# A change to a kernel

A Trainium2 kernel in raw Bass. Each change is traced through the code before it is run; then its result is given, and at the end why.

## The inputs

From the reference program:

~~~python
kernel_name = 'mk_gps_d2_gnn_r16_a771d1'
~~~

The reference program's inputs, by name, type and shape:

~~~text
x: float32 [625, 1024]
src: int32 [20000]
dst: int32 [20000]
edge_type_8: int32 [20000]
L0_gnn_weight: float32 [8, 1024, 1024]
L0_gnn_root: float32 [1024, 1024]
L0_gnn_bias: float32 [1024]
L0_gnn_w_gate: float32 [2048, 1024]
L0_gnn_b_gate: float32 [1024]
L0_mix_Wq: float32 [1024, 1024]
L0_mix_bq: float32 [1024]
L0_mix_Wk: float32 [1024, 1024]
L0_mix_bk: float32 [1024]
L0_mix_Wv: float32 [1024, 1024]
L0_mix_bv: float32 [1024]
L0_mix_Wo: float32 [1024, 1024]
L0_mix_bo: float32 [1024]
L0_ffn_q_nw: float32 [255, 1024]
L0_ffn_q_nb: float32 [255]
L0_ffn_q_w1: float32 [256, 1024, 16]
L0_ffn_q_b1: float32 [256, 16]
L0_ffn_q_w2: float32 [256, 16, 1024]
L0_ffn_q_b2: float32 [256, 1024]
L0_ffn_k_nw: float32 [255, 1024]
L0_ffn_k_nb: float32 [255]
L0_ffn_k_w1: float32 [256, 1024, 16]
L0_ffn_k_b1: float32 [256, 16]
L0_ffn_k_w2: float32 [256, 16, 1024]
L0_ffn_k_b2: float32 [256, 1024]
L0_ffn_v_nw: float32 [255, 1024]
L0_ffn_v_nb: float32 [255]
L0_ffn_v_w1: float32 [256, 1024, 16]
L0_ffn_v_b1: float32 [256, 16]
L0_ffn_v_w2: float32 [256, 16, 1024]
L0_ffn_v_b2: float32 [256, 1024]
L0_ffn_f_nw: float32 [255, 1024]
L0_ffn_f_nb: float32 [255]
L0_ffn_f_w1: float32 [256, 1024, 16]
L0_ffn_f_b1: float32 [256, 16]
L0_ffn_f_w2: float32 [256, 16, 1024]
L0_ffn_f_b2: float32 [256, 1024]
L1_gnn_W: float32 [1024, 1024]
L1_gnn_b: float32 [1024]
L1_mix_Wq: float32 [1024, 1024]
L1_mix_bq: float32 [1024]
L1_mix_Wk: float32 [1024, 1024]
L1_mix_bk: float32 [1024]
L1_mix_Wv: float32 [1024, 1024]
L1_mix_bv: float32 [1024]
L1_mix_Wo: float32 [1024, 1024]
L1_mix_bo: float32 [1024]
L1_ffn_index_b: int32 [128]
L1_ffn_index_t: int32 [128]
L1_ffn_sw1: float32 [512, 1024]
L1_ffn_sb1: float32 [512]
L1_ffn_sw2: float32 [512, 1024]
L1_ffn_sb2: float32 [512]
L1_ffn_sw3: float32 [1024, 512]
L1_ffn_sb3: float32 [1024]
L1_ffn_s_ln_g: float32 [512]
L1_ffn_s_ln_b: float32 [512]
L1_ffn_sg_w: float32 [1, 1024]
L1_ffn_sg_b: float32 [1]
L1_ffn_eg_w: float32 [8, 1024]
L1_ffn_eg_b: float32 [8]
L1_ffn_exp_bias: float32 [8]
L1_ffn_ew1: float32 [8, 512, 1024]
L1_ffn_eb1: float32 [8, 512]
L1_ffn_ew2: float32 [8, 512, 1024]
L1_ffn_eb2: float32 [8, 512]
L1_ffn_ew3: float32 [8, 1024, 512]
L1_ffn_eb3: float32 [8, 1024]
L1_ffn_sel_ln_g: float32 [512]
L1_ffn_sel_ln_b: float32 [512]
~~~

## The kernel

This version passes the check below. Parts that the changes do not touch are left out, as marked.

~~~python
from contextlib import ExitStack
import numpy as np
import concourse.bass as bass
from concourse import mybir
F32 = mybir.dt.float32
BF16 = mybir.dt.bfloat16
F32R = mybir.dt.float32r
I32 = mybir.dt.int32
U32 = mybir.dt.uint32
U16 = mybir.dt.uint16
F16 = mybir.dt.float16
ALU = mybir.AluOpType
# ... lines 13 to 15 left out
T = 125
NT = N // T
HC = 313
NC2 = 2 * HC
D = 1024
P = 128
KC = D // P
R = 8
E = 20000
# ... lines 25 to 35 left out
RUNS = {"q": [(0, 9), (9, STEPS)], "k": [(0, STEPS)], "v": [(0, STEPS)], "f": [(0, STEPS)]}
# ... lines 37 to 47 left out
EXACT = 4096
HEAVY = E // (EXACT + 1)
REGION = NT * HC
# ... lines 51 to 69 left out
def step_jobs(f, part):
    first, last = RUNS[f][part]
    return [(f"steps_{f}{part}", 2 * (last - first))]
# ... lines 73 to 86 left out
    at = BESIDE.index((name, m))
    return range(at * PACKS // len(BESIDE), (at + 1) * PACKS // len(BESIDE))
AT, SLOT, JOB = {}, [], {}
def _job(name, i, slot):
    AT[name, i] = len(SLOT)
# ... lines 92 to 94 left out
for _name, _n in ([(f"ln0_back{_t}", 1) for _t in range(NT)] + [("gate_x", 8)] + mix_jobs(0) + [("root", m) for m in range(ROOTS, 8)]
                  + [(f"{k}{r}", n) for r in range(R) for k, n in (("cnt", 1), ("agg", 8), ("rel", 8))]
# ... lines 97 to 112 left out
    for _i in [_n] if _name == "root" else range(_n):
# ... lines 114 to 121 left out
        if (_name, _i) in (("gate_x", 1), ("rel0", 1)):
            _job("sums" if _name == "gate_x" else "heavy", 0, _next)
# ... lines 124 to 130 left out
def output_job(f, step):
    for part, (first, last) in enumerate(RUNS[f]):
        if first <= step < last:
            return JOB[f"steps_{f}{part}"] + min(2 * (step - first) + 2, 2 * (last - first) - 1)
# ... lines 135 to 165 left out
def gps_kernel(nc, x_tok, xT, wts, tree_w, tree_b2, tree_tab, edges, cols, mix_rows, tree, ident_rows, gate_cols, gate_rows, eb12, eb3,
               sel_rows, idx_rows, idx_cols, out, chunks, n_pieces):
    piece_total = sum(n_pieces.values()) + 4 * 2 * STEPS
    dense_first = n_pieces["first"] + n_pieces["nodes_f"] + 4 * 2 * STEPS
    ctx = ExitStack()
    with ctx:
        at_byte = {}
        def sb(name, shape, dt=F32):
            at_byte[name] = (nc.sbuf_base + 31) // 32 * 32
            return ctx.enter_context(nc.sbuf_tensor(name, shape, dt))
        def rounded_view(name, of, n, skip=0):
            return nc.alloc_sbuf_tensor_at(name, [P, n], F32R, offset=at_byte[of] + 4 * skip)
        def sem(name):
            return ctx.enter_context(nc.semaphore(name))
        x_dram, res_dram, xn_dram = (nc.dram_tensor(n, (P, KC, NC2), F32).ap()
                                     for n in ("x_spill", "residual_spill", "xn_spill"))
        rows_dram = nc.dram_tensor("rows_xn", (N, D), F32).ap()
        out_dram = {f: nc.dram_tensor(f"sorted_out_{f}", (NT * P, D), F32).ap() for f in "qkvf"}
        big = sb("big", [P, 7, 5120])
        ring = [sb(f"ring{i}", [P, 1024]) for i in range(RING)]
        asum_wide = sb("asum", [P, NT * NC2 + 2])
        asum = asum_wide[:, 0:NT * NC2].rearrange("p (t n) -> p t n", t=NT)
# ... lines 188 to 198 left out
        iota_n = sb("iota_n", [P, NC2])
# ... lines 200 to 212 left out
        counts = area[0:T, 0:BUCKETS * HC].bitcast(U16)
# ... lines 214 to 234 left out
        pack_out = [asum_flat[0:T, 1990 + HC * u:1990 + HC * (u + 1)].bitcast(BF16) for u in range(2)]
        iota_h = asum_flat[:, 2616:2616 + HC].bitcast(F16)
        no_record = asum_flat[:, 1990:1990 + 2 * slots]
        tri_p = tmp_b[:, 0:P]
        rel = asum[0:T, :, :]
        all_counts = counts[:, 0:NT * NC2]
        def parts_view(name, high, low):
            return [rounded_view(f"{name}_{n}", "big", KC * NC2 + 2, 5120 * b)[:]
                    for n, b in (("high", high), ("low", low))]
        def blocks_of(part):
            return part[:, 0:KC * NC2].rearrange("p (k n) -> p k n", k=KC)
        high_slot = [rounded_view(f"high_{t}", t, 1024)[:] for t in ("tmp_a", "tmp_b")]
        dense_slot = {(b, i): rounded_view(f"dense_{b}_{i}", "big", 1024, 5120 * b + 1024 * i)[:]
                      for b in (2, 5) for i in range(5)}
        front_slot = [rounded_view(f"front_{i}", "big", 1024, 5120 * 4 + at)[:] for i, at in enumerate(
# ... lines 250 to 265 left out
            return dense_slot[5, IN_TURN.index((name, m)) % AHEAD]
        low_slot = [rounded_view(f"low_{i}", f"ring{i}", 1024)[:] for i in range(RING)]
        mean_parts = parts_view("mean", 0, 1)
        u_parts = parts_view("u", 6, 2)
        sums_parts = parts_view("sums", 4, 3)
# ... lines 271 to 280 stand in the diff
                     rounded_view("bias_rows1", "asum", 2 * D, 1040)[0:2, :]]
        bias_signs = [rounded_view("bias_signs0", "big", P, 5120 * 4 + 6 * D)[0:2, :],
                      rounded_view("bias_signs1", "tree_sb", P)[0:2, :]]
        heavy_raw = area[0:HEAVY, 12960:12960 + HC]
        heavy_high = rounded_view("heavy_high", "big", NC2, 5120 * 4 + 13280)[0:HEAVY, :]
        heavy_low = rounded_view("heavy_low", "big", NC2 + 2, 5120 * 4 + 13920)[0:HEAVY, :]
        heavy_row = area[0:HEAVY, 14560:14560 + NC2]
# ... lines 288 to 290 left out
        heavy_key = heavy_cols[0:T, 16:16 + NT * HEAVY].rearrange("p (t j) -> p t j", t=NT)
        heavy_found = heavy_cols[0:HEAVY, 40:40 + HEAVY]
        heavy_own, heavy_here = (heavy_cols[0:HEAVY, 48 + i:49 + i] for i in range(2))
        heavy_int = heavy_cols[0:HEAVY, 52:55].bitcast(I32)
        heavy_parts = heavy_cols[0:HEAVY, 56:58]
        heavy_f = heavy_cols[0:HEAVY, 64:64 + R]
        heavy_i = heavy_cols[0:HEAVY, 80:80 + R].bitcast(I32)
        xn_rows_dram = nc.dram_tensor("xn_rows_spill", (P, NT, D), F32).ap()
        gate_dram = nc.dram_tensor("gate_spill", (P, KC, NC2), F32).ap()
        cnt_dram = nc.dram_tensor("counts_spill", (T, (R - 1) * NT, HC), F32).ap()
# ... lines 301 to 304 left out
        def pair(j, rows=P):
            return halves(ps[SLOT[j]][0:rows, :])[:, :, 0:HC]
        piece_in = [sem(f"piece_in{i}") for i in range(RING)]
        pieces_used = sem("pieces_used")
        product_ready = sem("product_ready")
# ... lines 310 to 353 left out
        ids_ready = sem("ids_ready")
        keys_ready = sem("keys_ready")
        heavy_found_ready = sem("heavy_found_ready")
        heavy_x_in = sem("heavy_x_in")
        heavy_x_ready = sem("heavy_x_ready")
# ... lines 359 to 364 stand in the diff
        front_x_low = sem("front_x_low")
        front_high = sem("front_high")
        front_low = sem("front_low")
        dense_high = sem("dense_high")
# ... lines 369 to 399 left out
        x_heavy = shared[0:HEAVY, :]
        x_heavy_round = rounded_view("x_heavy_round", "hid_plan_heads", D)[0:HEAVY, :]
# ... lines 402 to 411 left out
        perm = {f: route_part(f, 3 * NC2, NT * HC)[0:T].bitcast(BF16).rearrange("p (t n) -> p t n", t=NT)
                for f in "qkv"}
        id_cols = {f: route_part(f, 3 * NC2 + NT * HC, 8)[0:T].bitcast(BF16)[:, 0:3 * NT].rearrange(
# ... lines 415 to 428 left out
        y_high = rounded_view("y_high", "big", 5120, 5120 * 3)[0:T, :].rearrange("p (t d) -> p t d", t=NT)
        y_low = rounded_view("y_low", "big", 5120, 5120 * 2)[0:T, :].rearrange("p (t d) -> p t d", t=NT)
        perm_f = rounded_view("perm_f", "big", NT * (NC2 + 2), 5120 * 6 + 1640)[0:T, :].rearrange(
# ... lines 432 to 466 left out
        adjT = asum[0:T, :, :]
# ... lines 468 to 476 left out
        eb_rows = rounded_view("eb_rows", "asum", 2 * HID, 1024)[0:2 * EXPERTS, :]
        eb_signs = rounded_view("eb_signs", "asum", EXPERTS * P, 2048)[0:2 * EXPERTS, :]
# ... lines 479 to 499 left out
        def _(sp):
# ... lines 501 to 503 left out
            for dst, src in ((col[:], cols), (tree_sb[:], tree)):
                sp.dma_start(dst, src).then_inc(consts_in, 16)
            n = [0]
            def load_piece(src, turn=0):
# ... lines 508 to 510 left out
                sp.dma_start(ring[at % RING][:], src).then_inc(piece_in[at % RING], 16)
# ... lines 512 to 526 left out
            def load_tree(fi):
# ... lines 528 to 534 left out
                for first, last in RUNS["qkvf"[fi]]:
                    turns = turns_of((first, last))
# ... lines 537 to 542 left out
                    for step in range(first + turns * UNROLL, last):
                        if step + 1 < last:
# ... lines 545 to 551 left out
            load_run(n_pieces["first"] + n_pieces["nodes_f"], n_pieces["last"])
# ... lines 553 to 557 left out
        def _(pool):
            pool.iota(iota_n[:], [[1, NC2]], base=0, channel_multiplier=0,
# ... lines 560 to 581 left out
            for name, m in BESIDE:
                for n in packs_beside(name, m):
                    if n % SHARE == SHARE - 1:
                        continue
                    if n >= 3:
                        pool.wait_ge(product_ready, AT["pack", n - 3] + 1)
                    for c in range(2):
                        ins = pool.tensor_scalar(src_hot[n % 3][:, c, :], iota_n[:, 0:T],
                                                 sorted_rec[:, 2 * n + c, 0:1], None, ALU.is_equal)
                    ins.then_inc(sources_ready, 1)
                if (name, m) == ("root", ROOTS):
                    pool.wait_ge(xn_rows_spilled, 16)
                    pool.wait_ge(product_ready, AT["o0", KC - 1] + 1)
                    pool.dma_start(rows_of_slot(3), xn_rows_dram).then_inc(xn_rows_back, 16)
            pool.wait_ge(pack_added, packs)
            pool.iota(heavy_id, [[1, NT]], base=1, channel_multiplier=R * NT,
# ... lines 598 to 603 stand in the diff
                pool.indirect_dma_start(
                    heavy_raw, None, cnt_dram.rearrange("p b n -> (p b) n"),
                    bass.IndirectOffsetOnAxis(ap=heavy_i[:, r:r + 1].bitcast(U32), axis=0)
                ).then_inc(heavy_raw_in, 16)
            for n in range((R + 1) * KC):
# ... lines 609 to 612 left out
                if r == 0 and m >= 3:
                    t = m - 3
                    pool.wait_ge(product_ready, AT["agg0", KC - 1] + 1)
                    pool.wait_ge(x_high_ready, t + 1)
                    pool.tensor_tensor(x_low[:, t, :], tok(3)[:, t, :], x_high[:, t, :].bitcast(F32),
                                       ALU.subtract).then_inc(x_low_ready, 1)
                if n == 5:
                    pool.wait_ge(heavy_found_ready, 1)
                    pool.wait_ge(counts_stored, 16)
                    pool.indirect_dma_start(
# ... lines 623 to 630 stand in the diff
                    pool.dma_start(area[0:T, at:at + REGION].rearrange("p (t n) -> p t n", t=NT),
                                   cnt_dram[:, NT * (r + 3):NT * (r + 4), :]).then_inc(counts_back, 16)
            def weights_low(name, m):
                pool.wait_ge(dense_high, HIGH_ORDER.index((name, m)) + 1)
# ... lines 635 to 641 left out
            def ranks_hot(f):
                pool.wait_ge(operands_ready, stage(f"rank_{f}"))
                for t in range(NT):
                    ins = pool.tensor_scalar(perm[f][:, t, :], iota_n[0:T, :], rank_f[f][:, t:t + 1], None,
# ... lines 646 to 728 left out
            pool.wait_ge(product_ready, AT["o1", KC - 1] + 1)
            for dst, src in pick_loads:
                pool.dma_start(dst, src).then_inc(picks_in, 16)
# ... lines 732 to 735 left out
            for dst, src in moe_loads:
                pool.dma_start(dst, src).then_inc(rows_in, 16)
        @block.tensor
        def _(pe):
# ... lines 740 to 742 left out
            def mm(o, lhsT, rhs, start, stop, inc=None):
                ins = pe.matmul(o, lhsT, rhs, start=start, stop=stop)
                if inc is not None:
                    ins.then_inc(inc, 1)
                elif held[0]:
                    ins.then_inc(pieces_used, held[0])
                    held[0] = 0
                return ins
# ... lines 751 to 762 left out
            def feature_major(lhs_rhs, between=()):
                acc = begin(job.n + len(between))
                last = len(lhs_rhs) - 1
                for k, (lhsT, rhs) in enumerate(lhs_rhs):
                    for n in between[len(between) * k // KC:len(between) * (k + 1) // KC]:
                        count_pack(n)
                    for h in range(2):
                        mm(acc[0:lhsT.free_size(), 512 * h:512 * h + HC], lhsT,
                           rhs[:, HC * h:HC * (h + 1)], k == 0, k == last,
                           product_ready if (k, h) == (last, 1) else None)
                job.next()
            def count_pack(n):
                assert job.n == AT["pack", n]
# ... lines 776 to 778 left out
                for c in range(2):
                    for h in range(2):
                        ins = pe.matmul(acc[0:T, 512 * h:512 * h + HC], src_hot[n % 3][:, c, :],
                                        dst_hot[n % 2][:, c, HC * h:HC * (h + 1)], start=c == 0,
# ... lines 783 to 789 left out
            def split_rows(high, parts, wait, of_input=None, between=()):
# ... lines 791 to 795 left out
                for k in range(KC):
# ... lines 797 to 800 left out
                    for w, part in ((high, 0), (high, 1), (low, 0)):
                        for h in range(2):
                            at = NC2 * k + HC * h
                            mm(acc[:, 512 * h:512 * h + HC + 1], w[:, P * k:P * (k + 1)],
                               parts[part][:, at:at + HC + 1], (k, w is high, part) == (0, True, 0),
# ... lines 806 to 818 left out
            def dense_tokens(name, layer, bias):
                high, low = normed_parts if layer else mean_parts
                for t in range(NT):
                    acc = begin()
                    for k in range(KC):
# ... lines 824 to 830 left out
                        of = high_of(name, k)
                        for i, (part, w) in enumerate(((high, of), (high, low_slot[k]), (low, of))):
                            for h in range(2):
                                mm(acc[0:T, 512 * h:512 * h + 512], part[:, at:at + T],
# ... lines 835 to 840 left out
            def bias_product(acc, layer, bias):
                for h in range(2):
                    at = D * bias + 512 * h
                    mm(acc[0:T, 512 * h:512 * h + 512], bias_signs[layer][:, 0:T],
# ... lines 845 to 858 left out
            def square_sums(sq, kc):
                acc = begin()
                for k in range(kc):
                    pe.wait_ge(squares_ready, squares.next())
                    for h in range(2):
                        mm(acc[:, 512 * h:512 * h + HC], ones[:], sq[:, k, HC * h:HC * (h + 1)],
                           k == 0, k == kc - 1, product_ready if (k, h) == (kc - 1, 1) else None)
                job.next()
            def rows_of(src, t):
                acc = begin()
                for k in range(KC):
                    ins = pe.transpose(acc[0:T, P * k:P * (k + 1)], src[:, k, T * t:T * (t + 1)], ident[:])
# ... lines 871 to 879 left out
            def norm(name, src, b):
                for t in range(3):
                    rows_of(src, t)
                for t in range(NT):
                    await_one(pe, JOB[f"{name}_in{t}"])
                    turn_back(b, t)
                    if t + 3 < NT:
                        rows_of(src, t + 3)
# ... lines 888 to 903 left out
            def mix(layer):
# ... lines 905 to 908 left out
                for hp in range(KC):
                    acc = begin()
                    for t in range(NT):
                        mm(acc[:, 0:P], keys[:, t, P * hp:P * (hp + 1)], values[:, t, P * hp:P * (hp + 1)],
# ... lines 913 to 915 left out
                for hp in range(KC):
                    for t in range(NT):
                        mm(acc[:, 2 * hp:2 * hp + 2], keys[:, t, P * hp:P * (hp + 1)], ones[0:T, 0:2],
# ... lines 919 to 939 left out
                    for m in range(KC):
                        dense_rows("o1", m, heads_parts, None if m else lambda k: pe.wait_ge(heads_low, k + 1))
            mix(0)
            for m in range(ROOTS, KC):
# ... lines 944 to 959 stand in the diff
                if r == 0:
                    feature_major([(ones[0:T, :], rel[:, t, :]) for t in range(NT)])
# ... lines 962 to 976 stand in the diff
                               lambda: pe.wait_ge(low_ready, r * KC + m + 1))
                    if (r, m) == (0, 1):
                        pe.wait_ge(keys_ready, 1)
                        acc = begin()
                        for t in range(NT):
                            at = T * t if t < 4 else 512
                            mm(acc[0:HEAVY, at:at + T], heavy_key[:, t, :], ident[0:T, 0:T], True, True,
                               product_ready if t == NT - 1 else None)
                        job.next()
            for m in range(KC):
                split_rows(high_slot[m % 2], u_parts, lambda: pe.wait_ge(low_ready, R * KC + m + 1),
# ... lines 988 to 996 left out
            def route_keys(f):
# ... lines 998 to 1001 left out
                for t in range(NT):
                    for lt in range(2):
                        mm(acc[0:T, t:t + 1], mask[f][:, lt, T * t:T * (t + 1)], leaf_wide[:, lt, 0:1],
# ... lines 1005 to 1007 left out
                mm(acc[:, 0:1], tri, cnt[:, 0:1], True, True)
                mm(acc[:, 1:2], ones[:], cnt[:, 0:1], True, False)
                mm(acc[:, 1:2], tri, cnt[:, 1:2], False, True)
                for lt in range(2):
                    mm(acc[0:GROUPS, 512:513], below[:, lt, :], cnt[:, lt:lt + 1], lt == 0, lt == 1,
                       product_ready if lt else None)
                job.next()
            def route_order(f):
                if f == "f":
                    pe.wait_ge(operands_ready, stage("passed_f"))
                    acc = begin()
                    for s in range(NT):
                        for lt in range(2):
                            mm(acc[0:T, s:s + 1], passed[f][:, lt, T * s:T * (s + 1)], ones_bf[:, 0:1],
                               lt == 0, lt == 1, product_ready if (s, lt) == (NT - 1, 1) else None)
                else:
                    pe.wait_ge(perm_ready, "qkv".index(f) + 1)
                    acc = begin()
                    for s in range(NT):
                        for t in range(NT):
                            mm(acc[0:T, 3 * s:3 * s + 3], perm[f][:, t, T * s:T * (s + 1)], id_cols[f][:, t, :],
# ... lines 1029 to 1033 left out
                mm(acc[0:1, 0:STEPS], ones[0:GROUPS - 1, 0:1], over[f], True, True, product_ready)
# ... lines 1035 to 1038 left out
            def tree_steps(f, part=0):
                fi = "qkvf".index(f)
                first, last = RUNS[f][part]
                turns = turns_of((first, last))
                def hidden(step):
# ... lines 1044 to 1046 left out
                    for k in range(KC):
                        mm(acc[:, 0:T], w[:, P * k:P * (k + 1)], B4[:, k, bass.ds(tile * T, T)],
# ... lines 1049 to 1051 left out
                def output(parity, behind):
                    n = job.n - behind
# ... lines 1054 to 1056 left out
                    for h in range(2):
                        mm(acc[0:T, 512 * h:512 * h + 512], hid[:, 2 + parity, :],
# ... lines 1059 to 1061 left out
                if part == 0:
# ... lines 1063 to 1073 left out
                for step in range(first + turns * UNROLL, last):
                    if step + 1 < last:
                        hidden(step + 1)
                    output(step % 2, 2 if step + 1 < last else 1 if step == first else 2)
# ... lines 1078 to 1087 left out
            for t in range(NT):
                acc = begin()
                for s in range(NT):
                    at = T * s if s < 4 else 512
                    ins = pe.transpose(acc[0:T, at:at + T], asum[0:T, s, T * t:T * (t + 1)],
# ... lines 1093 to 1105 left out
            for s in range(NT):
                for t in range(NT):
                    mm(acc[0:T, 2 * s:2 * s + 2], perm["k"][:, t, T * s:T * (s + 1)], rv_cols[:, t, :],
# ... lines 1109 to 1143 left out
            for m in range(KC):
                acc = begin()
                for t in range(NT):
                    for part in (y_high, y_low):
                        for h in range(2):
                            mm(acc[:, 512 * h:512 * h + HC + 1], part[:, t, P * m:P * (m + 1)],
                               perm_f[:, t, HC * h:HC * h + HC + 1], (t, part is y_high) == (0, True),
                               t == NT - 1 and part is y_low,
                               product_ready if t == NT - 1 and part is y_low and h else None)
# ... lines 1153 to 1178 left out
            for k in range(KC):
                for t in range(NT):
                    mm(acc[:, P * k:P * (k + 1)], tok(4)[:, t, P * k:P * (k + 1)], hot_tok[:, t, :],
# ... lines 1182 to 1187 left out
            for k in range(KC):
                mm(acc[:, 0:9], moe_x[:, k, :], gate_w[:, k, :], k == 0, k == KC - 1,
                   product_ready if k == KC - 1 else None)
            job.next()
            def expert_hidden(e):
                for a in range(2):
                    acc = begin()
                    for k in range(KC):
                        if k % 2 == 0:
                            w = next_piece()
                        mm(acc[:, 0:512], moe_x[:, k, :], w[:, 512 * (k % 2):512 * (k % 2) + 512],
# ... lines 1199 to 1201 left out
                    mm(acc[:, 0:512], eb_signs[:, e * P:(e + 1) * P], eb_rows[:, HID * a:HID * (a + 1)],
# ... lines 1203 to 1255 left out
        def _(act):
# ... lines 1257 to 1262 left out
            def squares(src, sq, kc):
                for k in range(kc):
                    act.wait_ge(to_scalar, told.next())
                    act.activation(sq[:, k, :], src[:, k, :], ACT.Square).then_inc(squares_ready, 1)
# ... lines 1267 to 1271 left out
            def low_exp(j, shape_of, i, held_by, **bias):
# ... lines 1273 to 1276 left out
                if bias:
                    act.activation(t, halves(p[:])[:, :, 0:HC], ACT.Relu, scale=-1.0, **bias)
# ... lines 1279 to 1323 left out
            def front_rounded(name, m):
# ... lines 1325 to 1338 left out
                elif name == "root" and m < ROOTS:
                    act.wait_ge(product_ready, AT["root", m - 3] + 1)
# ... lines 1341 to 1344 left out
                elif name == "root":
                    act.wait_ge(product_ready, AT["root", m - 2] + 1)
                act.activation(high_of(name, m), ring[m][:], ACT.Copy).then_inc(front_high, 1)
            def weights_rounded(name, m):
                at = dense_first + KC * DENSE.index(name) + m
                act.wait_ge(piece_in[at % RING], 16 * (at // RING + 1))
                if name == "gcn" and m >= 2:
                    act.wait_ge(product_ready, AT["gcn", m - 2] + 1)
                if (name, m) == ("k1", 0):
                    act.wait_ge(bias_ready, 2)
                if (name, m) in IN_TURN:
                    i = IN_TURN.index((name, m))
                    before = IN_TURN[i - AHEAD] if i >= AHEAD else ("v1", NT - 1)
                    act.wait_ge(product_ready, (AT[f"q1_{before[1]}", 0] if before[0] == "q1" else AT[before]) + 1)
                act.activation(high_of(name, m), ring[m][:], ACT.Copy).then_inc(dense_high, 1)
            def take_packs(name, m):
                for n in packs_beside(name, m):
                    j = AT["pack", n]
# ... lines 1363 to 1365 left out
                    act.activation(halves(pack_out[n % 2]), halves(p[0:T, :])[:, :, 0:HC],
                                   ACT.Copy).then_inc(psum_free[SLOT[j]], 1)
            def tree_steps(f, part=0):
                func = ACT.Gelu if f == "f" else ACT.Relu
                fi = "qkvf".index(f)
                first, last = RUNS[f][part]
                turns = turns_of((first, last))
                job = Count(JOB[f"steps_{f}{part}"])
# ... lines 1374 to 1387 left out
                for step in range(first + turns * UNROLL + 1, last):
                    hidden(step, step % 2)
                    job.n += 2
            def root_of_var(t, of=ln_scale):
                act.wait_ge(to_scalar, told.next())
                act.activation(of[t % 2], of[t % 2], ACT.Sqrt).then_inc(from_scalar, 1)
            def take_turned(j, dst, t):
                p = out_ready_at(j)
                act.activation(dst[:, :, T * t:T * (t + 1)].rearrange("p (h k) n -> p h k n", h=2),
# ... lines 1397 to 1405 left out
            def norm(name, dst, twice=False):
                for t in range(NT + 2):
# ... lines 1408 to 1411 left out
                    if t >= 2 and dst is None:
                        round_turned(JOB[f"{name}_back{t - 2}"], t - 2)
                    elif t >= 2:
                        take_turned(JOB[f"{name}_back{t - 2}"], dst, t - 2)
# ... lines 1416 to 1418 left out
            def take_block(name, m, dst, bias):
                j = AT[name, m]
                act.activation(halves(dst[:, m, :]), halves(out_ready_at(j)[:])[:, :, 0:HC], ACT.Identity,
# ... lines 1422 to 1442 left out
            def store_mixed(m):
                await_one(act, AT["o0", m])
# ... lines 1445 to 1457 left out
            def weights_high(r, m):
                act.wait_ge(piece_in[m], 16 * ((6 * KC + KC * r) // RING + 1))
                if m >= 2:
                    before = AT["gate" if r == R else f"rel{r}", m - 2]
                else:
                    before = AT[f"rel{r - 1}" if r else "root", m + KC - 2]
                act.wait_ge(product_ready, before + 1)
                act.activation(high_slot[m % 2], ring[m][:], ACT.Copy).then_inc(high_ready, 1)
            def relation_counts(r):
# ... lines 1467 to 1469 left out
                act.activation(rel_round[:, 0:NT * NC2] if r else rel.rearrange("p t n -> p (t n)"),
                               counts[:, at:at + NT * NC2], ACT.Copy).then_inc(rel_ready, 1)
            def heavy_rounded(r):
                act.wait_ge(heavy_raw_in, 16 * r)
                act.activation(heavy_high, heavy_raw.bitcast(U16), ACT.Copy).then_inc(heavy_high_ready, 1)
            act.wait_ge(pack_added, packs)
            relation_counts(0)
            for r in range(R):
                for m in range(2):
                    weights_high(r, m)
                for m in range(KC):
                    p = out_ready_at(AT[f"agg{r}", m])
                    act.activation(halves(mean_high[:, m, :]), halves(p[:])[:, :, 0:HC],
                                   ACT.Copy).then_inc(sums_high, 1)
                if r == 0:
                    act.wait_ge(counts_stored, 16)
                    act.wait_ge(counts_added, 1)
                    for t in range(NT):
                        act.activation(x_high[:, t, :], tok(3)[:, t, :], ACT.Copy).then_inc(x_high_ready, 1)
                if r + 1 < R:
                    relation_counts(r + 1)
                else:
                    act.wait_ge(counts_done, 1)
                    for stored in mix_stored:
                        act.wait_ge(stored, 16 * KC // 2)
                    act.dma_start(B4, res_dram).then_inc(res_back, 16)
# ... lines 1496 to 1506 stand in the diff
                act.activation(blocks_of(u_parts[0])[:, k, :], B2[:, k, :], ACT.Copy).then_inc(from_scalar, 1)
                if k >= KC - 2:
                    weights_high(R, k - KC + 2)
            act.dma_start(XN, xn_dram).then_inc(xn_back, 16)
            act.dma_start(X, xT).then_inc(x_in, 16)
            for m in range(2, KC):
                weights_high(R, m)
# ... lines 1514 to 1525 left out
            for f in "qkv":
                for t in range(NT):
                    take_turned(JOB[f"sort_{f}"] + t, B4, t)
                for part in range(len(RUNS[f])):
                    tree_steps(f, part)
# ... lines 1531 to 1534 left out
            for t in range(NT):
                act.wait_ge(to_scalar, told.next())
                act.activation(probs[:, t, 0:N], probs[:, t, 0:N], ACT.Exp, bias=row_max[:, t:t + 1],
                               scale=D ** -0.5, accum_out=row_sum[:, t:t + 1]).then_inc(from_scalar, 1)
# ... lines 1539 to 1541 left out
            for m in range(KC):
                j = JOB["sort_f"] + m
                act.activation(halves(B4[:, m, :]), halves(out_ready_at(j)[:])[:, :, 0:HC],
# ... lines 1545 to 1551 left out
            for m in range(KC):
                p = out_ready_at(JOB["agg_l1"] + m)
                act.activation(halves(blocks_of(sums_parts[0])[:, m, :]), halves(p[:])[:, :, 0:HC],
# ... lines 1555 to 1598 left out
        def _(v):
            job = Count()
            heard = Count()
            def product(rows=P):
                v.wait_ge(product_ready, job.now() + 1)
                p = pair(job.n, rows)
                job.next()
                return p
            def wide(rows=P):
                v.wait_ge(product_ready, job.now() + 1)
                p = ps[SLOT[job.n]][0:rows, :]
# ... lines 1610 to 1617 left out
            def norm(name, dst, b, twice=False):
# ... lines 1619 to 1621 left out
                if dst is None:
                    pad_parts(normed_parts)
                else:
                    v.memset(dst[:, :, N:NC2], 0.0)
                def rows(t):
# ... lines 1627 to 1629 left out
                def variance(t):
# ... lines 1631 to 1635 left out
                    if name == "ln2":
                        v.wait_ge(tile_back[t], 16)
                        j = JOB[f"ln2_in{t}"]
                        v.tensor_tensor(rows(t), ps[SLOT[j]][0:T, :], tok(b)[:, t, :],
                                        ALU.add).then_inc(psum_free[SLOT[j]], 1)
                        v.drain()
                    for h in range(2):
                        v.bn_stats(ln_stats[u][:, h, :], rows(t)[:, 512 * h:512 * h + 512])
# ... lines 1644 to 1646 left out
                    if twice:
# ... lines 1648 to 1651 left out
                        v.scalar_tensor_tensor(ln_scale[u], ln_aggr[u][:, 1:2], D / (D - 1), ln_scale[u],
# ... lines 1653 to 1657 left out
                for t in range(NT):
# ... lines 1659 to 1668 left out
                    ins = v.tensor_scalar(tok(b)[:, t, :], rows(t), ln_aggr[u][:, 0:1], ln_scale[u],
# ... lines 1670 to 1678 left out
            def end_parts(parts):
                for part in parts:
                    v.tensor_copy(part[:, KC * NC2:], iota_n[:, 0:2])
            def pad_parts(parts):
                end_parts(parts)
                for part in parts:
                    v.tensor_scalar(blocks_of(part)[:, :, N:NC2], iota_n[:, 0:KC].unsqueeze(2), 0.0, None, ALU.mult)
# ... lines 1686 to 1712 left out
            def layernorm(src, dst, kc, eps, ready, unbiased=False, affine=False):
# ... lines 1714 to 1717 left out
                for k in range(kc):
                    v.tensor_tensor(dst[:, k, :], src[:, k, :], mu[:], ALU.subtract).then_inc(to_scalar, 1)
# ... lines 1720 to 1732 left out
                for k in range(kc):
                    if affine:
                        v.scalar_tensor_tensor(dst[:, k, :], dst[:, k, :], bias("ln_g", k), rstd[:],
                                               ALU.mult, ALU.mult)
                    else:
                        ins = v.tensor_tensor(dst[:, k, :], dst[:, k, :], rstd[:], ALU.mult)
# ... lines 1739 to 1745 left out
            def take_token_major(b):
                for t in range(NT):
                    v.tensor_copy(tok(b)[:, t, 0:D], wide(T)).then_inc(freed(), 1)
            def add_product(acc, k, name=None):
                dst = halves(acc[:, k, :])
                if name is None:
                    v.tensor_tensor(dst, product(), dst, ALU.add).then_inc(freed(), 1)
# ... lines 1753 to 1795 left out
            def mix_norm(layer, hp):
                of = head_norm[hp % 2]
# ... lines 1798 to 1894 left out
            def route_order(f):
# ... lines 1896 to 1913 left out
                v.tensor_tensor(plan[:, fi, 1, :], iota_n[0:1, 0:STEPS], groups, ALU.subtract).then_inc(freed(), 1)
                v.drain()
                v.engine_nop().then_inc(plan_ready, 1)
            def tree_steps(f, part=0):
                fi = "qkvf".index(f)
                first, last = RUNS[f][part]
# ... lines 1920 to 1936 left out
                if part == 0:
# ... lines 1938 to 1951 left out
                for step in range(first + turns * UNROLL, last):
                    if step + 1 < last:
# ... lines 1954 to 1983 left out
            v.tensor_tensor(in_bucket, bucket_f.unsqueeze(1).broadcast_to(every),
                            iota_n[0:E_P, 0:BUCKETS].unsqueeze(2).broadcast_to(every), ALU.is_equal)
# ... lines 1986 to 1995 left out
            assert AT["sums", 0] == NT + 2
            v.wait_ge(product_ready, AT["sums", 0] + 1)
            p = ps[SLOT[AT["sums", 0]]][0:E_P, :]
            v.tensor_scalar(in_all, p[:, 512:512 + BUCKETS], float(PACK - 1), None, ALU.add)
            v.tensor_tensor(first_b, p[:, 0:BUCKETS], in_part,
                            ALU.subtract).then_inc(psum_free[SLOT[AT["sums", 0]]], 1)
# ... lines 2002 to 2042 left out
            v.wait_ge(product_ready, AT["gate_x", KC - 1] + 1)
# ... lines 2044 to 2048 left out
            v.tensor_copy(iota_h, iota_n[:])
            v.drain()
            half = packs // 2
            for first in (0, half):
                of_packs = [1, half, BUCKETS]
                v.tensor_tensor(passed_packs, ends_b[0:1, :].unsqueeze(1).broadcast_to(of_packs),
                                iota_n[0:1, first:first + half].unsqueeze(2).broadcast_to(of_packs), ALU.is_le)
# ... lines 2056 to 2062 left out
            def pack_onehots(n):
                if n >= packs:
                    return
                if n >= 2:
                    v.wait_ge(product_ready, AT["pack", n - 2] + 1)
# ... lines 2068 to 2075 left out
            def add_packs(name, m):
                for n in packs_beside(name, m):
                    b = v.value_load(pack_bucket[:, n:n + 1], min_val=0, max_val=BUCKETS - 1)
                    acc = counts[:, bass.ds(b * NC2, NC2)]
                    j = AT["pack", n]
# ... lines 2081 to 2118 left out
            v.tensor_copy(rel_round[:, NT * NC2:], iota_n[0:T, 0:2])
            v.tensor_copy(ones_round, ones[:])
# ... lines 2121 to 2125 left out
            def heavy_keys():
# ... lines 2127 to 2131 left out
                v.tensor_copy(heavy_key, heavy_max.unsqueeze(2).broadcast_to([T, NT, HEAVY])
                              ).then_inc(keys_ready, 1)
            def heavy_rows():
                p = wide(HEAVY)
# ... lines 2136 to 2138 left out
                for j in range(HEAVY):
# ... lines 2140 to 2144 left out
                v.tensor_tensor(heavy_found, heavy_found, ident[0:HEAVY, 0:HEAVY], ALU.mult)
# ... lines 2146 to 2159 left out
                v.scalar_tensor_tensor(heavy_own, heavy_parts[:, 0:1], float(R - 1), heavy_parts[:, 1:2],
                                       ALU.mult, ALU.add)
                v.drain()
                v.tensor_scalar(heavy_own, heavy_own, -float(NT), None, ALU.add)
                v.drain()
                v.tensor_scalar(heavy_f, iota_n[0:HEAVY, 0:R], float(NT), heavy_own, ALU.mult, ALU.add)
                v.drain()
# ... lines 2167 to 2173 stand in the diff
                v.tensor_copy(heavy_row, heavy_raw.bitcast(U16))
# ... lines 2175 to 2180 stand in the diff
            def u_rest(k):
                scalar_done()
                high, low = (blocks_of(x)[:, k, :] for x in u_parts)
                v.tensor_tensor(low, B2[:, k, :], high.bitcast(F32), ALU.subtract).then_inc(u_low_ready, 1)
            for r in range(R):
# ... lines 2186 to 2188 left out
                for m in range(KC):
# ... lines 2190 to 2193 left out
                    if r == 0 and m < R - 1:
                        add_counts(R - 1 - m)
                if r == 0:
                    heavy_keys()
                if r == R - 1:
                    v.tensor_copy(rel.rearrange("p t n -> p (t n)"), all_counts).then_inc(counts_done, 1)
                v.drain()
                for m in range(KC):
# ... lines 2202 to 2204 left out
                    if r == R - 1:
                        ins.then_inc(to_scalar, 1)
                        if m == 0:
                            end_parts(u_parts)
                        else:
                            u_rest(m - 1)
# ... lines 2211 to 2217 stand in the diff
            v.wait_ge(xn_back, 16)
            for k in range(KC):
                v.tensor_tensor(B4[:, k, :], B4[:, k, :], XN[:, k, :], ALU.add)
            for k in range(KC):
# ... lines 2222 to 2236 left out
            v.tensor_reduce(dis, asum[0:T, :, 0:N], AX_X, ALU.add)
            v.drain()
            v.tensor_scalar(dis, dis, 1.0, None, ALU.add).then_inc(to_scalar, 1)
            for s in range(NT):
                diag = asum[0:T, s, T * s:T * (s + 1)]
# ... lines 2242 to 2245 left out
            for s in range(NT):
                ins = v.tensor_scalar(asum[0:T, s, :], asum[0:T, s, :], dis[:, s:s + 1], None, ALU.mult)
# ... lines 2248 to 2284 left out
            for t in range(NT):
                s = product(T)
                v.tensor_copy(probs[:, t, 0:HC], s[:, 0, :])
                v.tensor_copy(probs[:, t, HC:N], s[:, 1, 0:N - HC])
# ... lines 2289 to 2291 left out
                v.tensor_scalar(row_max[:, t:t + 1], row_max2[:, t:t + 1], -float(D) ** -0.5, None,
# ... lines 2293 to 2430 left out
            v.tensor_scalar(hot_m, iota_n[:], c2, None, ALU.is_equal)
# ... lines 2432 to 2497 left out
            last = wide()
            v.tensor_tensor(e_acc[:, 0:D // 2], last[:, 0:D // 2], e_acc[:, 0:D // 2], ALU.add).then_inc(half_added, 1)
            v.tensor_tensor(e_acc[:, D // 2:], last[:, D // 2:], e_acc[:, D // 2:], ALU.add).then_inc(freed(), 1)
# ... lines 2501 to 2618 left out
~~~

## The check

Each version is built for the chip and then run in the instruction-level simulator with its race detector on. The run must end, and the outputs must be finite and agree with the reference within bounds. A version can fail by a data race, a semaphore race, a deadlock, NaN or inf, wrong values, a read of memory that it has not written, or a refusal by the build. The simulator fills memory that was never written with NaN and refuses most reads of bytes that still belong to an earlier tile.

## Change 1, to the kernel above

~~~diff
--- before.py
+++ after.py
@@ -271,10 +271,13 @@
         normed_parts = parts_view("normed", 0, 6)
         heads_parts = parts_view("heads", 3, 4)
         mean_high, mean_low = (blocks_of(m) for m in mean_parts)
-        rel_round = rounded_view("rel_round", "asum", NT * NC2 + 2)[0:T, :]
+        rel_rows = rounded_view("rel_round", "asum", NT * NC2 + 2)
+        rel_round = rel_rows[0:T, :]
         ones_round = rounded_view("ones_round", "big", P, 5120 * 4 + 15200)[:]
         x_low = rounded_view("x_low", "big", 5 * D, 5120 * 3)[0:T, :].rearrange("p (t d) -> p t d", t=NT)
-        x_high = rounded_view("x_high", "big", 5 * D, 5120 * 4 + 7832)[0:T, :].rearrange("p (t d) -> p t d", t=NT)
+        x_high_rows = rounded_view("x_high", "big", 5 * D, 5120 * 4 + 7832)[:].rearrange("p (t d) -> p t d", t=NT)
+        x_high = x_high_rows[0:T, :, :]
+        behind = [min(P - T, HEAVY - (P - T) * t) if HEAVY > (P - T) * t else 0 for t in range(NT)]
         bias_raw = [big[0:2, 4 + i, 0:2 * D] for i in range(2)]
         bias_high = [rounded_view(f"bias_high{i}", "big", 2 * D, 5120 * (4 + i) + 2 * D)[0:2, :] for i in range(2)]
         bias_rows = [rounded_view("bias_rows0", "big", 2 * D, 5120 * 4 + 4 * D)[0:2, :],
@@ -359,6 +362,8 @@
         heavy_raw_in = sem("heavy_raw_in")
         heavy_high_ready = sem("heavy_high_ready")
         heavy_low_ready = sem("heavy_low_ready")
+        heavy_x_placed = sem("heavy_x_placed")
+        heavy_placed = sem("heavy_placed")
         low_ready = sem("low_ready")
         u_low_ready = sem("u_low_ready")
         front_x_high = sem("front_x_high")
@@ -598,6 +603,11 @@
                       allow_small_or_imprecise_dtypes=True).then_inc(ids_ready, 1)
             pool.dma_start(cnt_dram, area[0:T, REGION:R * REGION].rearrange("p (b n) -> p b n", n=HC)
                            ).then_inc(counts_stored, 16)
+            def heavy_behind(dst, src, done):
+                for t in range(NT):
+                    if behind[t]:
+                        at = sum(behind[:t])
+                        pool.dma_start(dst[T:T + behind[t], t, :], src[at:at + behind[t], :]).then_inc(done, 16)
             def heavy_counts(r):
                 if r > 1:
                     pool.wait_ge(heavy_low_ready, r - 1)
@@ -623,8 +633,16 @@
                         x_heavy, None, xn_rows_dram.rearrange("p t d -> (p t) d"),
                         bass.IndirectOffsetOnAxis(ap=heavy_i[:, 0:1].bitcast(U32), axis=0)
                     ).then_inc(heavy_x_in, 16)
-                if m == 5 and r + 1 < R:
+                if m == (3 if r else 5) and r + 1 < R:
                     heavy_counts(r + 1)
+                if n == KC - 1:
+                    pool.wait_ge(heavy_x_ready, 1)
+                    heavy_behind(x_high_rows, x_heavy_round, heavy_x_placed)
+                if m == KC - 1 and r + 1 < R:
+                    pool.wait_ge(heavy_low_ready, r + 1)
+                    pool.wait_ge(product_ready, AT[f"agg{r}", KC - 1] + 1)
+                    heavy_behind(rel_rows[:, 0:NT * NC2].rearrange("p (t n) -> p t n", t=NT),
+                                 heavy_low[:, 0:NC2], heavy_placed)
                 if m == KC - 1 and r >= 1 and r + 4 < R:
                     at = REGION * COUNTS_AT[r + 4]
                     pool.wait_ge(rel_ready, r + 1)
@@ -944,16 +962,15 @@
                 dense_rows("root", m, mean_parts, between=packs_beside("root", m))
             taken_all()
             pe.wait_ge(xn_rows_back, 16)
-            def sources(rows, heavy):
+            def sources(rows):
                 acc = begin()
                 per = len(rows) // NT
                 for i, row in enumerate(rows):
+                    last = i == len(rows) - 1
                     for h in range(2):
                         at = NC2 * (i // per) + HC * h
-                        mm(acc[:, 512 * h:512 * h + HC + 1], row, rel_round[:, at:at + HC + 1], i == 0, False)
-                for h in range(2):
-                    mm(acc[:, 512 * h:512 * h + HC + 1], heavy, heavy_low[:, HC * h:HC * h + HC + 1], False, True,
-                       product_ready if h else None)
+                        mm(acc[:, 512 * h:512 * h + HC + 1], row, rel_rows[0:row.shape[0], at:at + HC + 1], i == 0,
+                           last, product_ready if last and h else None)
                 job.next()
             for r in range(R):
                 pe.wait_ge(rel_ready, r + 1)
@@ -962,15 +979,15 @@
                     for m in range(KC):
                         feature_major([(tok(3)[:, t, P * m:P * (m + 1)], rel[:, t, :]) for t in range(NT)])
                 else:
-                    pe.wait_ge(heavy_low_ready, r)
-                    sources([ones_round[0:T, :]] * NT, ones_round[0:HEAVY, :])
+                    pe.wait_ge(heavy_placed, 16 * sum(b > 0 for b in behind) * r)
+                    sources([ones_round[0:T + behind[t], :] for t in range(NT)])
                     if r == 1:
                         pe.wait_ge(x_low_ready, NT)
-                        pe.wait_ge(heavy_x_ready, 1)
+                        pe.wait_ge(heavy_x_placed, 16 * sum(b > 0 for b in behind))
                     for m in range(KC):
                         of = slice(P * m, P * (m + 1))
-                        sources([part[:, t, of] for t in range(NT) for part in (x_high, x_low)],
-                                x_heavy_round[:, of])
+                        sources([row for t in range(NT)
+                                 for row in (x_high_rows[0:T + behind[t], t, of], x_low[:, t, of])])
                 taken_all()
                 for m in range(KC):
                     split_rows(high_slot[m % 2], mean_parts,
@@ -1496,11 +1513,13 @@
                     act.dma_start(B5, gate_dram).then_inc(gate_back, 16)
                 for m in range(2, KC):
                     weights_high(r, m)
+                    if m == 5 and 0 < r < R - 1:
+                        heavy_rounded(r + 1)
                 if r == 0:
                     act.wait_ge(heavy_x_in, 16)
                     act.activation(x_heavy_round, x_heavy, ACT.Copy).then_inc(heavy_x_ready, 1)
-                if r + 1 < R:
-                    heavy_rounded(r + 1)
+                if r == 0:
+                    heavy_rounded(1)
             for k in range(KC):
                 act.wait_ge(to_scalar, told.next())
                 act.activation(B3[:, k, :], B2[:, k, :], ACT.Tanh)
@@ -2167,7 +2186,6 @@
                 v.tensor_tensor(heavy_f[:, 0:1], heavy_parts[:, 0:1], heavy_parts[:, 1:2], ALU.add)
                 v.drain()
                 v.tensor_copy(heavy_i, heavy_f).then_inc(heavy_found_ready, 1)
-                v.tensor_copy(heavy_low[:, NC2:], iota_n[0:HEAVY, 0:2])
                 v.drain()
             def heavy_rest(r):
                 v.wait_ge(heavy_high_ready, r)
@@ -2175,6 +2193,8 @@
                 v.drain()
                 v.tensor_tensor(heavy_row, heavy_row, heavy_high.bitcast(F32), ALU.subtract)
                 v.drain()
+                if r > 1:
+                    v.wait_ge(heavy_placed, 16 * sum(b > 0 for b in behind) * (r - 1))
                 v.tensor_scalar(heavy_low[:, 0:NC2], heavy_row, heavy_here, None, ALU.mult
                                 ).then_inc(heavy_low_ready, 1)
                 v.drain()
@@ -2211,7 +2231,7 @@
                     v.drain()
                     if (r, m) == (0, 1):
                         heavy_rows()
-                    if m == KC - 2 and r + 1 < R:
+                    if m == (KC - 4 if r else KC - 2) and r + 1 < R:
                         heavy_rest(r + 1)
             u_rest(KC - 1)
             v.wait_ge(res_back, 16)
~~~

### Trace

1. Hunks in order.
- Views: `rel_rows` is the `asum` alias over all 128 partitions, and `x_high_rows` likewise. `behind` lists spare rows per tile.
- Two new semaphores: `heavy_x_placed`, `heavy_placed`.
- Pool: `heavy_behind` issues DMAs. `heavy_counts(r+1)` moves to m=3 for r≥1. New waits stand at n=7 and at each m=7 with r + 1 < R.
- PE: `sources` loses its separate heavy matmuls and uses taller operands; two waits change.
- ACT: `heavy_rounded(r+1)` moves inside the weight loop for r=1..6.
- Vector: the copy into `heavy_low[:, NC2:]` is removed, `heavy_rest` gains a wait, and it is called at m=4 for r≥1.

2. Constants. `NC2` is 626 and T is 125. The views `probs[:, t, HC:N]` and `T * s if s < 4 else 512` fit N=625 and NT=5. HEAVY = 20000 // 4097 = 4 and P−T = 3. So `behind` = [min(3,4), min(3,1), 0, 0, 0] = [3,1,0,0,0]. Each `heavy_behind` issues two DMAs, sources 0:3 and 3:4, which cover all four heavy rows. `sum(b > 0 for b in behind)` is 2, so every call adds 32.

3. Arithmetic of `sources`. For counts there are 5 rows, per=1; for features 10 rows, per=2, so `i // per` is the tile in both. Tile 0 uses K=128, tile 1 K=126, the rest 125; `x_low` rows stay 125 and take `rel_rows[0:125]`. Heavy row j meets x heavy row j because both sides use the same placement. The heavy product is counted once, with the high part only, as before. Start is at i=0 per half and stop at the last i; the halves sit 512 fp32 apart, hence in separate banks, so one `first_mm` does not clear the other half's bits.

4. Is each operand legal? Matmul operands start at partition 0. `row.shape[0]` is an AP's shape. The DMAs start at partition 125, take partitions from dim 0 and are issued by Pool. The Trainium skill's DMA page says a float32r destination always casts, and a cast must be issued from GpSimd; that holds here. Sources were already written through F32R views, so values do not change.

5. The removed pad copy needs care. With h=1, at=313 and width 314, the moving operand covers columns 313..626. For tile 0 that includes column 626 on partitions 125..127; `heavy_behind` writes column 626 only on partition 125 (tile 1's row). For tile 1, column 1252 on partition 125 is also outside the placement. The old pad in `heavy_low` no longer serves anything, since only `heavy_low[:, 0:NC2]` is read.
Who wrote those three words? They lie in `asum` on partitions 125..127, below column 1990. `pack_out` begins at 1990, and `no_record` and `iota_h` span all partitions above that. The pack operands `src_hot[n % 3][:, c, :]` and `dst_hot[n % 2][:, c, ...]` are all-partition BF16-style tiles: two dst_hot of 2·626 two-byte entries take 1252 words, and three src_hot take 375. That would fit under 1990, but the declarations are left out. If they lie there, the words hold zeros and ones, finite in pairs.

6. Does a stale word reach the result? For tile 0, moving column 626 feeds only output column 512+313. The consumers take `halves(p[:])[:, :, 0:HC]`, so column 313 is dropped. Only a never-written word would matter; printed lines do not show one. This remains a residual risk.

7. Rows of `x_high_rows` on partitions 125..127. The range is big columns 28312..33431, and `heavy_raw` begins at 20480+12960=33440, past its end. `counts` uses only 0:T. Each DMA writes all 1024 columns that `row` reads. Block 5 and `u_parts[0]` overlap it later. The B5 load stands after the loop over `out_ready_at(AT[f"agg{r}", m])`, which follows PE's reads, and PE waits `heavy_x_placed` at 32. Earlier users are separated by Pool's `pack_added` and `heavy_x_ready` waits.

8. Round 0 by hand. Pool n=5 gathers x and issues `heavy_counts(1)`. ACT passes weights_high(0,7), which needs rel0 item 5, served by Pool's low part n=5. Then it rounds x (`heavy_x_ready`=1) and `heavy_rounded(1)` follows on `heavy_raw_in`≥16. Vector, after rel0 item 6, runs `heavy_rest(1)`. Pool n=7 waits for `heavy_x_ready` 1, `heavy_low_ready` 1 and agg0. The low-part lines are left out, but they stand ahead of these branches, so rel0 item 7 is not held up. `heavy_placed` becomes 32 and PE's r=1 wait is 32.

9. Round 1, and r=6. Pool m=3: `heavy_counts(2)` waits `heavy_low_ready` 1, already met. That wait also covers Vector's reads of `heavy_raw` and `heavy_high`. ACT after weights_high(1,5), which needs rel1 item 3, waits `heavy_raw_in` 32. Vector at m=4 waits `heavy_high_ready` 2; ACT needs nothing later than item 3 from PE, so no cycle forms. Vector then waits `heavy_placed` 32 before overwriting `heavy_low`. Pool m=7 waits `heavy_low_ready` 2 and agg1's last product, then places: 64. PE r=2 waits 64. At r=6 Pool places for 7, reaching 224; PE waits 32·7=224. ACT runs r=1..6 giving heavy 2..7. No gap.

10. Can mixed DMA completions meet a wait early? The skill's DMA page warns about two DMAs sharing a semaphore. Here each wait is for the full total of both, and the next pair is issued only after Pool sees `heavy_low_ready` r+1 and agg r, both of which follow the previous full wait. An intermediate value satisfies nothing.

11. Could placing rows overwrite what PE still reads? `pool.wait_ge(product_ready, AT[f"agg{r}", KC - 1] + 1)` orders the write after all reads of round r. The ACT write of `rel_round` is on 0:125 only, disjoint from 125..127. `heavy_low` is no longer read by PE, so the DMA is its only reader, held by Vector's new wait. `ones_round` is a 128-partition view copied from `ones`, so K=128 is supplied.

12. Weighing. The riskiest access is the placement into the spare rows of `rel_rows`, closed by the agg wait in Pool and the 32·r wait in PE. The three pad words rest on unseen writes, yet their output column is discarded. No printed line leads to a fault, so the forecast is a pass.

Verdict before the run: it passes the check (chance of passing: 77 in 100).

### Result

The version read memory that it had not written, or went out of bounds.

~~~text
RuntimeError: Attempt to read data for sbuf tensor rel_round_88 (id: 67) accessed memory that's potentially conflicting with
  - asum (line 175, 
~~~

## Trying a fix

The message, cut after "asum (line 175, ", refuses a read through `rel_round` of bytes that still belong to `asum`. For half h=1, `sources` reads HC+1=314 columns from NC2*t+313, so tile t also reads column NC2*(t+1). With `behind` [3,1,0,0,0], the placement fills columns 0..625 on partitions 125..127 and 626..1251 on 125. The taller operands therefore read column 626 on partitions 126 and 127, and column 1252 on 125, which nothing printed writes through this view. Step 5 lists these words; step 6's discarded output does not excuse their read. The line at fault is the NC2-wide placement. This repair writes each pad without touching the neighbouring tile's heavy row. Using only even tiles leaves room for 628-column rows; engine writes would need partition start 125.

~~~diff
--- before.py
+++ after.py
@@ -278,5 +278,5 @@
         x_high_rows = rounded_view("x_high", "big", 5 * D, 5120 * 4 + 7832)[:].rearrange("p (t d) -> p t d", t=NT)
         x_high = x_high_rows[0:T, :, :]
-        behind = [min(P - T, HEAVY - (P - T) * t) if HEAVY > (P - T) * t else 0 for t in range(NT)]
+        behind = [0 if t % 2 else min(P - T, max(0, HEAVY - (P - T) * (t // 2))) for t in range(NT)]
         bias_raw = [big[0:2, 4 + i, 0:2 * D] for i in range(2)]
         bias_high = [rounded_view(f"bias_high{i}", "big", 2 * D, 5120 * (4 + i) + 2 * D)[0:2, :] for i in range(2)]
@@ -608,5 +608,5 @@
                     if behind[t]:
                         at = sum(behind[:t])
-                        pool.dma_start(dst[T:T + behind[t], t, :], src[at:at + behind[t], :]).then_inc(done, 16)
+                        pool.dma_start(dst(t)[T:T + behind[t], :], src[at:at + behind[t], :]).then_inc(done, 16)
             def heavy_counts(r):
                 if r > 1:
@@ -638,10 +638,9 @@
                 if n == KC - 1:
                     pool.wait_ge(heavy_x_ready, 1)
-                    heavy_behind(x_high_rows, x_heavy_round, heavy_x_placed)
+                    heavy_behind(lambda t: x_high_rows[:, t, :], x_heavy_round, heavy_x_placed)
                 if m == KC - 1 and r + 1 < R:
                     pool.wait_ge(heavy_low_ready, r + 1)
                     pool.wait_ge(product_ready, AT[f"agg{r}", KC - 1] + 1)
-                    heavy_behind(rel_rows[:, 0:NT * NC2].rearrange("p (t n) -> p t n", t=NT),
-                                 heavy_low[:, 0:NC2], heavy_placed)
+                    heavy_behind(lambda t: rel_rows[:, NC2 * t:NC2 * (t + 1) + 2], heavy_low, heavy_placed)
                 if m == KC - 1 and r >= 1 and r + 4 < R:
                     at = REGION * COUNTS_AT[r + 4]
@@ -2187,4 +2186,5 @@
                 v.drain()
                 v.tensor_copy(heavy_i, heavy_f).then_inc(heavy_found_ready, 1)
+                v.tensor_copy(heavy_low[:, NC2:], iota_n[0:HEAVY, 0:2])
                 v.drain()
             def heavy_rest(r):
~~~

`behind` becomes [3,0,1,0,0]: the rows cover columns 0..627 on 125..127 and 1252..1879 on 125, disjoint and below 1990. Tile 0 reads to column 626, tile 2 to 1878, so every word is written through `rel_round`. Two DMAs remain per placement, so the counts of 32 hold. The restored copy supplies finite pads before `heavy_low_ready`. Remaining risks are left-out users of these spare words and a fault in the new ordering that the early stop hid. Chance of passing: 77 in 100.

The patched version passed the check.

The run confirms that the check accepts the new layout and found no fault hidden behind the first; the patched version was not run on a chip. The patch cures the fault: each taller row now arrives with its pad. It keeps the change except for the restored pad copy, gives up the tightest packing of spare rows, and leaves the number of DMAs and waits as it was. The even-tile layout and the restored pad copy were only tested together.

## Why change 1 failed

The deciding rule is the check's own: it refuses most reads of bytes that still belong to an earlier tile, this matmul operand's read among them, so a row read by `sources` needs all its columns, the extra one included, written as `rel_round`. Before the change that view had 125 rows, and the heavy rows came from `heavy_low` with its own pad.

On a chip the extra column reaches only output column 313 of each half, which the printed `[:, :, 0:HC]` reads drop, so only the checker objects (not run). The repair satisfies the checker.

The trace in hindsight. Step 5 found the three words and asked the right question, but answered it with a guess about where `dst_hot` and `src_hot` lie, although it said their declarations are left out. It also treated any finite value from an earlier use as good enough.

Step 6 then closed on "Only a never-written word would matter". That is false in this check, because `rounded_view("rel_round", "asum", ...)` gives the same bytes a second name. A write as `asum` or as a packing tile would not have helped.

The printed widths of the placement and of the read, set side by side, gave enough to forecast a failure, so step 12 was wrong that no printed line leads to a fault. The patched version makes the two agree by placing rows with their pad. The dropped output column, correctly seen in step 6, bears on the result's values, not on whether the read is allowed.

To carry over. When a change makes an operand of an aliased view taller, check every added row over the full width read, pad column included, for a write under that view's own name; a discarded output column does not excuse the read in this check.
